# A change to a kernel

A Trainium2 kernel in raw Bass. Each change is traced through the code before it is run; then its result is given, and at the end why.

## The inputs

From the reference program:

~~~python
kernel_name = 'mk_seq_postln_d2_jaxref_r8_f668f7'
~~~

The reference program's inputs, by name, type and shape:

~~~text
L0_attn_inp: float32 [16, 256, 128]
L0_attn_W_in: float32 [128, 512]
L0_attn_conv_w: float32 [4, 1, 256]
L0_attn_conv_b: float32 [256]
L0_attn_W_x: float32 [256, 32]
L0_attn_W_dt: float32 [256, 256]
L0_attn_b_dt: float32 [256]
L0_attn_W_out: float32 [256, 128]
L0_attn_A: float32 [256, 16]
L0_attn_D: float32 [256]
L0_ffn_w_gate: float32 [352, 128]
L0_ffn_w_up: float32 [352, 128]
L0_ffn_w_down: float32 [128, 352]
L1_attn_Wq: float32 [128, 128]
L1_attn_Wk: float32 [128, 128]
L1_attn_Wv: float32 [128, 128]
L1_attn_Wo: float32 [128, 128]
L1_attn_lambda_q1: float32 [8]
L1_attn_lambda_k1: float32 [8]
L1_attn_lambda_q2: float32 [8]
L1_attn_lambda_k2: float32 [8]
L1_attn_ln_w: float32 [16]
L1_attn_ln_b: float32 [16]
L1_ffn_k0: bool [256, 512]
L1_ffn_k1: bool [512, 512]
L1_ffn_k2: bool [512, 128]
L1_ffn_s0: float32 []
L1_ffn_s1: float32 []
L1_ffn_s2: float32 []
~~~

## The kernel

This version passes the check below. Parts that the changes do not touch are left out, as marked.

~~~python
import math
from contextlib import ExitStack
import concourse.bass as bass
from concourse import mybir
ALU = mybir.AluOpType
ACT = mybir.ActivationFunctionType
AX = mybir.AxisListType
F32 = mybir.dt.float32
BF16 = mybir.dt.bfloat16
I32 = mybir.dt.int32
U8 = mybir.dt.uint8
P = 128
BATCH, SEQ, DM = 16, 256, 128
TILES = BATCH * SEQ // P
GT = 4
GTOK = GT * P
GROUPS = TILES // GT
# ... lines 18 to 26 left out
MAMBA_COLS, MAMBA_N = layout([
    ("w_in", 2 * DI), ("w_x", CH * 2 * NS), ("w_dt", CH * DI), ("w_out", CH * DM),
    ("conv_r", TAPS * DI), ("conv_b", CH), ("b_dt", CH), ("skip", CH), ("decay", CH * NS),
])
HID = 352
QB = 16
FFN_N = 2 * 3 * DM + HID
ATT_COLS, ATT_N = layout([
    ("wqkv", 3 * DM), ("wo", DM), ("cos", 2 * DM), ("sin", 2 * DM), ("lam", 32), ("lnwc", 1), ("lnbc", 1),
])
HEADS = 8
ATT_RING = 3
STACK, MAX_ROW = 72, 96
KB_N = (2 + 4) * 512 + 4 * DM
LAMBDA_INIT = 0.8 - 0.6 * math.exp(-0.3 * 12)
def wait(eng, sem, value):
    if not (isinstance(value, int) and value <= 0):
        eng.wait_ge(sem, value)
def min_group(a, b):
    return min(a, b) if isinstance(a, int) else a
class Ctx:
    pass
def layer_norm_stats(dve, nc, r, stats, mv, veps, chain, base):
    tiles = r.shape[1]
    for j in range(tiles):
        last = nc.vector.bn_stats(stats[:, j, :], r[:, j, :])
    last.then_inc(chain, 1)
    dve.wait_ge(chain, base + 1)
    nc.vector.tensor_copy(veps[:, 0:1], stats[:, 0, 0:1])
    for j in range(tiles):
        last = nc.vector.bn_aggr(mv[:, j, :], stats[:, j, :])
    last.then_inc(chain, 1)
    dve.wait_ge(chain, base + 2)
def normalize_tiles(nc, out, r, mv, rstd, done):
    for j in range(r.shape[1]):
# ... lines 62 to 67 stand in the diff
    LAG = 4
    NQ, QS = 4, NS // 4
    POOL_C = [c == 1 and s % 3 != 1 for s in range(NS) for c in range(CH)]
    SKIP_AT = 14
    ctx = ExitStack()
    with ctx:
        def sb(name, shape, dt=F32):
            return ctx.enter_context(nc.sbuf_tensor("m_" + name, shape, dt))
        def ps(name, shape, dt=F32):
            return ctx.enter_context(nc.psum_tensor("m_" + name, shape, dt))
        def sem(name):
            return ctx.enter_context(nc.semaphore("m_" + name))
# ... lines 80 to 84 left out
        ident = k.ident[:]
# ... lines 86 to 105 left out
        stats = sb("stats", [P, GT, 6])
        mv = sb("mv", [P, GT, 2])
        veps = sb("veps", [P, GT])
        rstd = sb("rstd", [P, GT])
# ... lines 110 to 144 left out
        r_ready = sem("r_ready")
        stat_chain = sem("stat_chain")
        rstd_ready = sem("rstd_ready")
        norm_chain = sem("norm_chain")
# ... lines 149 to 156 left out
        def _(sp):
            for m in range(GROUPS):
                sp.wait_ge(bc_took, m + 1)
                sp.dma_start(k.bcd[m % 2], bcs[:]).then_inc(bc_out, 16)
                sp.wait_ge(bc_out, 16 * (m + 1))
                for q in range(NQ):
                    last = 2 * QS * (q + 1)
                    wait(sp, drive_ready, UNITS * (m - 1) + last)
                    sp.dma_start(Bt[:, QS * q:QS * q + QS, :], dram_rows(m, QS * q)).then_inc(b_in[q], 16)
                    if m:
                        wait(sp, hcd_ready, on_dve(m - 1, last))
                        wait(sp, hcp_ready, on_pool(m - 1, last))
                    sp.dma_start(Ct[:, QS * q:QS * q + QS, :], dram_rows(m, NS + QS * q)).then_inc(c_in[q], 16)
        @block.vector
        def _(dve):
            def scan(n, i):
# ... lines 173 to 184 left out
                nc.vector.tensor_tensor_scan(out, dA[g % RA][:].rearrange("p a b -> p (a b)"), dBu[:, g % RD],
                                             0.0, ALU.mult, ALU.add).then_inc(scan_ready, 1)
            def times_c(n, i):
# ... lines 188 to 193 left out
                nc.vector.tensor_tensor(hC[:, g % RH], hS[:, s % RS] if c else hP[:], Ct[:, s],
                                        ALU.mult).then_inc(hcd_ready, 1)
            def drive_factor(m, c):
                dve.wait_ge(delta_ready, CH * m + c + 1)
                nc.vector.tensor_tensor(du[:, m % 2, c], delta[:, m % 2, c], u[:, m % 2, c],
                                        ALU.mult).then_inc(du_ready, 1)
            def leave(m):
                dve.wait_ge(acc_done, UNITS * (m + 1))
                dve.wait_ge(gate_ready, m + 1)
                for c in range(CH):
                    nc.vector.tensor_tensor(yg[:, c], yac[c][:], gate[:, c], ALU.mult).then_inc(y_step, 1)
            def residual(m):
                dve.wait_ge(out_ready, m + 1)
                nc.vector.scalar_tensor_tensor(
                    out=r[:].rearrange("p a b -> p (a b)"),
                    in0=k.x_all[:, GT * m:GT * m + GT, :].rearrange("p a b -> p (a b)"), scalar=2.0,
                    in1=pp[1][:], op0=ALU.mult, op1=ALU.add).then_inc(r_ready, 1)
            def stat(m):
                dve.wait_ge(r_ready, m + 1)
                layer_norm_stats(dve, nc, r, stats, mv, veps, stat_chain, 3 * m)
                nc.vector.tensor_scalar(veps[:], mv[:, :, 1], LN_EPS, None, ALU.add).then_inc(stat_chain, 1)
            def normalize(m):
                dve.wait_ge(rstd_ready, m + 1)
                normalize_tiles(nc, k.x_all[:, GT * m:GT * m + GT, :], r, mv, rstd, norm_chain)
            nc.vector.memset(xT[:], 0.0).then_inc(zeros_ready, 1)
            dve.wait_ge(k.ident_loaded, 16)
            nc.vector.tensor_scalar(center[:], ident, -1.0 / DM, None, ALU.add).then_inc(center_ready, 1)
            for a in dA:
                nc.vector.memset(a[:], 0.0).then_inc(zeros_ready, 1)
            dve.wait_ge(k.mprm_loaded, 16)
            dve.wait_ge(wz_ready, 1)
            for t in range(TAPS):
                nc.vector.tensor_tensor(wk[:, t], pp[1][:, 0:DI], conv_r[:, DI * t:DI * t + DI],
# ... lines 227 to 232 stand in the diff
            for n in range(GROUPS + 1):
                for i in range(UNITS):
                    if n < GROUPS:
                        scan(n, i)
                        if i and not POOL_C[i - 1]:
# ... lines 238 to 243 stand in the diff
                        stat(n - 1)
                    if i in (27, 28) and n + 1 < GROUPS:
                        drive_factor(n + 1, i - 27)
                    if i == 30 and n >= 1:
                        normalize(n - 1)
                if n < GROUPS and not POOL_C[UNITS - 1]:
                    times_c(n, UNITS - 1)
            dve.wait_ge(norm_chain, GROUPS)
        @block.scalar
        def _(act):
# ... lines 254 to 260 left out
            def silus(m):
                for c in range(CH):
                    act.wait_ge(conv_done, CH * m + c + 1)
                    wait(act, y_step, CH * (m - 1))
                    nc.scalar.activation(u[:, m % 2, c], pp[c][:], ACT.Silu,
                                         bias=conv_b[:, c:c + 1]).then_inc(u_ready, 1)
# ... lines 267 to 275 left out
            def softplus(m, c, step):
                src = pp[1 - c]
                if step == 0:
                    act.wait_ge(dt_done, CH * m + c + 1)
                    wait(act, delta_ready, CH * (m - 1) + c + 1)
                    nc.scalar.activation(sp_r[:, c], src[:], ACT.Relu, bias=b_dt[:, c:c + 1]).then_inc(sp_step, 1)
                elif step == 1:
                    nc.scalar.activation(sp_a[:, c], src[:], ACT.Abs, bias=b_dt[:, c:c + 1]).then_inc(sp_step, 1)
                else:
                    act.wait_ge(sp_step, 7 * m + 3 * c + 2)
                    nc.scalar.activation(sp_a[:, c], sp_a[:, c], ACT.Exp, scale=-1.0).then_inc(sp_step, 1)
            def log(m):
                act.wait_ge(sp_step, 7 * m + 6)
                nc.scalar.activation(sp_a[:].rearrange("p a b -> p (a b)"), sp_a[:].rearrange("p a b -> p (a b)"),
                                     ACT.Ln, bias=1.0).then_inc(sp_step, 1)
            def decays(n, i):
# ... lines 292 to 296 left out
                nc.scalar.activation(dA[g % RA][:, :, 1:SEQ],
                                     delta[:, n % 2, c].rearrange("p (a b) -> p a b", a=2)[:, :, 1:SEQ],
                                     ACT.Exp, scale=decay[:, NS * c + s:NS * c + s + 1]).then_inc(decay_ready, 1)
            def step(m, i):
# ... lines 301 to 312 left out
                if i == 31 and m + 1 < GROUPS:
# ... lines 314 to 322 left out
            for n in range(GROUPS):
                for i in range(UNITS):
                    decays(n, i)
                    if n + 1 < GROUPS:
# ... lines 327 to 330 left out
        def _(pool):
            def sum_delta(m, c):
                pool.wait_ge(sp_step, 7 * m + 7)
                nc.gpsimd.tensor_tensor(delta[:, m % 2, c], sp_a[:, c], sp_r[:, c], ALU.add).then_inc(delta_ready, 1)
            def drive(n, i):
# ... lines 336 to 342 left out
                nc.gpsimd.tensor_tensor(dBu[:, g % RD], du[:, n % 2, c], Bt[:, s], ALU.mult).then_inc(drive_ready, 1)
            def times_c(n, i):
                s = i // CH
                g = UNITS * n + i
                pool.wait_ge(scan_ready, g + 1)
                pool.wait_ge(c_in[s // QS], 16 * (n + 1))
                wait(pool, acc_done, g - RH + 1)
# ... lines 350 to 355 stand in the diff
            for n in range(GROUPS + 1):
                for i in range(UNITS):
                    if n < GROUPS:
                        drive(n, i)
                    a, b = (n, i - LAG) if i >= LAG else (n - 1, UNITS + i - LAG)
                    if 0 <= a < GROUPS and POOL_C[b]:
# ... lines 362 to 367 stand in the diff
        @block.tensor
        def _(pe):
            def mm(out, lhsT, rhs, start=True, stop=True):
                return nc.tensor.matmul(out, lhsT, rhs, start=start, stop=stop)
            def turn_x(m):
                wait(pe, z_took, CH * (m - 1) + 1)
                for j in range(GT):
                    last = nc.tensor.transpose(pp[0][:, P * j:P * j + P], k.x_all[:, GT * m + j, :], ident)
# ... lines 376 to 382 left out
            def z_proj(m, c):
                if c == 0:
                    pe.wait_ge(sp_step, 7 * m + 5)
                else:
                    pe.wait_ge(sp_step, 7 * m + 2)
                    wait(pe, r_ready, m - 1)
# ... lines 389 to 402 left out
            def accumulate(n, i):
# ... lines 404 to 413 left out
                mm(yac[c][:], ident, hC[:, g % RH], s == 0, s == NS - 1).then_inc(acc_done, 1)
            def project_out(m):
                pe.wait_ge(y_step, CH * m + CH)
                pe.wait_ge(sp_step, 7 * min(m + 2, GROUPS - 1) + 2)
# ... lines 418 to 422 left out
            def step(m, i):
# ... lines 424 to 437 left out
                if i == 26 and m + 1 < GROUPS:
# ... lines 439 to 452 left out
            for n in range(GROUPS + 1):
                for i in range(UNITS):
                    if n < GROUPS:
                        accumulate(n, i)
                    if n + 1 < GROUPS:
                        step(n + 1, i)
                    if i == 16 and n >= 1:
# ... lines 460 to 468 stand in the diff
            return ctx.enter_context(nc.sbuf_tensor("f_" + name, shape, dt))
        def ps(name, shape, dt=F32):
# ... lines 471 to 488 stand in the diff
        xqT = sb("xqT", [P, GTOK])
# ... lines 490 to 500 stand in the diff
        th = [ps(f"th{i}", [P, 512]) for i in range(2)]
        dn = ps("dn", [P, GT, DM])
        w_turned = sem("w_turned")
        w_copied = sem("w_copied")
        x_turned = sem("x_turned")
        x_copied = sem("x_copied")
        up_ready = sem("up_ready")
        silu_ready = sem("silu_ready")
        hid_ready = sem("hid_ready")
# ... lines 510 to 516 stand in the diff
        def blocks(eng, body, first=-1):
            for n in range(first, 2):
                body(n)
            with eng.Fori(2, GROUPS - 1) as n:
                body(n)
            for n in range(GROUPS - 1, GROUPS + 2):
# ... lines 523 to 561 stand in the diff
            zeros, ones = (k.fill_dram[i:i + 1].unsqueeze(1) for i in range(2))
            n, w = MAX_ROW - STACK, 2 * HEADS * SEQ
            k.const_loads = 0
            for dst, src in [(t[STACK:MAX_ROW], zeros.broadcast_to([n, ATT_RING, w])) for t in (k.qs, k.ks)] + [
                    (k.ks[MAX_ROW:MAX_ROW + 3], ones.broadcast_to([3, ATT_RING, w]))]:
                sp.dma_start(dst.rearrange("p r m t -> p r (m t)"), src).then_inc(k.const_loaded, 16)
                k.const_loads += 1
            for slot in range(ATT_RING):
                sp.dma_start(k.vx[:, slot].rearrange("p t h c -> p t (h c)"),
                             k.vrow_dram.unsqueeze(1).broadcast_to([P, SEQ // P, HEADS * 32])).then_inc(k.const_loaded, 16)
# ... lines 572 to 627 stand in the diff
            blocks(pool, body, 0)
        @block.scalar
        def _(act):
            for n, dst in enumerate((wgT, wuT)):
                act.wait_ge(w_turned, n + 1)
                nc.scalar.activation(dst[:], (gp[0], up[0])[n][:, 0:HID], ACT.Copy).then_inc(w_copied, 1)
            act.wait_ge(w_turned, 3)
# ... lines 635 to 646 stand in the diff
                        wait(act, down_ready, GT * (n - 1) + j - 1)
                        src = th[j % 2][:, 0:len(HC) * P].rearrange("p (c t) -> p c t", c=len(HC))
                        full = len(HC) - 1
                        nc.scalar.activation(hqT[:, j % 2, 0:full], src[:, 0:full], ACT.Copy)
                        rows = HC[-1][1]
                        nc.scalar.activation(hqT[0:rows, j % 2, full], src[0:rows, full], ACT.Copy).then_inc(h_copied, 1)
                if has(n, 1):
                    act.wait_ge(x_turned, n + 2)
                    wait(act, up_ready, GT * (n + 1))
                    nc.scalar.activation(xqT[:], tx[:], ACT.Copy).then_inc(x_copied, 1)
            blocks(act, body)
        @block.tensor
# ... lines 659 to 665 stand in the diff
                    last = nc.tensor.transpose(dst[:, at:at + rows], wq[0:rows, a:a + DM], ident[0:rows, 0:rows])
                last.then_inc(w_turned, 1)
            for c, (at, rows) in enumerate(HC):
                a = 2 * len(HC) * DM + at
                last = nc.tensor.transpose(tx[0:rows, P * c:P * c + P], wq[:, a:a + rows], ident)
            last.then_inc(w_turned, 1)
            pe.wait_ge(w_copied, 3)
            def body(n):
                if has(n, 0):
                    pe.wait_ge(x_copied, n + 1)
                    for j in range(GT):
                        wait(pe, silu_ready, GT * n + j - 1)
                        wait(pe, hid_ready, GT * n + j - 1)
                        xt = xqT[:, P * j:P * j + P]
                        nc.tensor.matmul(gp[j % 2][:, 0:HID], xt, wgT[:], start=True, stop=True)
                        nc.tensor.matmul(up[j % 2][:, 0:HID], xt, wuT[:], start=True, stop=True).then_inc(up_ready, 1)
# ... lines 682 to 689 stand in the diff
                            last = nc.tensor.transpose(th[j % 2][0:rows, at:at + P], hq[:, j, at:at + rows], ident)
                        last.then_inc(h_turned, 1)
                    def down(j):
# ... lines 693 to 701 stand in the diff
                        down(j)
# ... lines 703 to 709 stand in the diff
            blocks(pe, body)
def attention_phase(nc, k):
    NH, HD, MAPS, VW = HEADS, 8, 2 * HEADS, 16
    TS = SEQ // P
    ROWS, MROW = STACK, MAX_ROW
# ... lines 715 to 720 left out
    ctx = ExitStack()
    with ctx:
        def sb(name, shape, dt=F32):
            return ctx.enter_context(nc.sbuf_tensor("a_" + name, shape, dt))
        def ps(name, shape, dt=F32):
            return ctx.enter_context(nc.psum_tensor("a_" + name, shape, dt))
        def sem(name):
            return ctx.enter_context(nc.semaphore("a_" + name))
        prm, qs, ks = k.aprm, k.qs, k.ks
# ... lines 730 to 739 left out
        wo_w = sb("wo_w", [P, DM])
# ... lines 741 to 767 left out
        stats = sb("stats", [P, TS, 6])
        mv = sb("mv", [P, TS, 2])
        veps = sb("veps", [P, TS])
        rstd = sb("rstd", [P, TS])
# ... lines 772 to 811 left out
        r_ready = sem("r_ready")
        stat_chain = sem("stat_chain")
        rstd_ready = sem("rstd_ready")
        norm_chain = sem("norm_chain")
# ... lines 816 to 824 left out
        def has(n, lag):
            return not isinstance(n, int) or 0 <= n + lag < BATCH
        block = ctx.enter_context(nc.Block())
        @block.sync
        def _(sp):
            def body(n, slot):
                m, s = n + 2, (slot + 2) % RING
                if has(n, 2):
                    sp.wait_ge(split_p, 2 * m + 2)
                    for i in range(2):
                        sp.dma_start(k.parts[i].rearrange("a p t -> p a t"), part[:, :, i, :]).then_inc(parts_out, 16)
                    sp.wait_ge(parts_out, 32 * m + 32)
                    q3 = k.parts[0].rearrange("a (d m) t -> (a d) (m t)", m=MAPS)
                    k3 = k.parts[1].rearrange("a (d m) t -> d a (m t)", m=MAPS)
                    sp.dma_start(qs[0:ROWS, s].rearrange("r m t -> r (m t)"),
                                 q3.unsqueeze(1).broadcast_to([3 * HD, 3, MAPS * SEQ])).then_inc(q_in, 16)
                    for a in range(3):
                        sp.dma_start(ks[24 * a:24 * a + 24, s].rearrange("r m t -> r (m t)"), k3).then_inc(q_in, 16)
                if has(n, 1):
                    sp.wait_ge(nmT_ready, n + 2)
# ... lines 845 to 849 left out
        def _(dve):
# ... lines 851 to 854 left out
            nc.vector.tensor_tensor(lam4[:], lam[:, 0:4:2, :], lam[:, 1:4:2, :], ALU.mult).then_inc(lam_chain, 1)
            dve.wait_ge(lam_chain, 1)
            nc.vector.tensor_reduce(lam2[:], lam4[:], AX.X, ALU.add).then_inc(lam_chain, 1)
            nc.vector.tensor_scalar(wo_w[:], wo, col("lnwc"), 1.0 - LAM0, ALU.mult, ALU.mult).then_inc(const_ready, 1)
            dve.wait_ge(const_ready, 2)
            nc.vector.tensor_scalar(lnb[:], lnb[:], col("lnbc"), None, ALU.mult).then_inc(const_ready, 1)
            dve.wait_ge(lam_chain, 3)
            nc.vector.scalar_tensor_tensor(out=neg_lam[:], in0=lam2[:, 0:1], scalar=-1.0, in1=lam2[:, 1:2],
                                           op0=ALU.mult, op1=ALU.add).then_inc(lam_chain, 1)
            dve.wait_ge(lam_chain, 4)
            nc.vector.tensor_scalar(neg_lam[:], neg_lam[:], -LAM0, None, ALU.add).then_inc(lam_chain, 1)
# ... lines 866 to 875 left out
            def split_max(n):
# ... lines 877 to 882 left out
                nc.vector.tensor_tensor(nmr[:, 0], nm[:], nmp[:, :, 0], ALU.subtract).then_inc(nm_chain, 1)
# ... lines 884 to 886 left out
                nc.vector.tensor_tensor(nmr[:, 1], nmr[:, 0], nmp[:, :, 1], ALU.subtract).then_inc(nm_chain, 1)
                dve.wait_ge(nm_chain, b + 4)
                nc.vector.tensor_copy(nmp[:, :, 2], nmr[:, 1]).then_inc(nm_chain, 1)
            def leave(m, g):
                dve.wait_ge(pv_turned, HG * m + g + 1)
                src = pv[g][:].rearrange("p e t -> p (e t)").rearrange("p (a b) -> p a b", b=32)
                nc.vector.reciprocal(rec[:, g], src[:, :, VW]).then_inc(left, 1)
                dve.wait_ge(left, 4 * m + 2 * g + 1)
                nc.vector.tensor_tensor(av[:, :, g].rearrange("p q e (j v) -> p q (e j) v", v=VW),
                                        src[:, :, 0:VW].rearrange("p (q a) v -> p q a v", q=TS),
                                        rec[:, g].rearrange("p (q a) -> p q a", q=TS).unsqueeze(3).broadcast_to(
                                            [P, TS, GM, VW]), ALU.mult).then_inc(left, 1)
            def difference(m):
# ... lines 900 to 902 left out
                nc.vector.scalar_tensor_tensor(out=o[:].rearrange("p (a j) v -> p a (j v)", j=GH), in0=pairs[:, :, 1],
                                               scalar=neg_lam[:, 0:1], in1=pairs[:, :, 0],
                                               op0=ALU.mult, op1=ALU.add).then_inc(o_ready, 1)
            def mean_square(m):
                dve.wait_ge(osq_ready, m + 1)
                wait(dve, rms_chain, 2 * m)
                nc.vector.tensor_reduce(ms[:], osq[:], AX.X, ALU.add).then_inc(ms_ready, 1)
            def head_norm(m):
                dve.wait_ge(rms_chain, 2 * m + 2)
                wait(dve, o_turned, m)
                nc.vector.tensor_tensor(on[:].rearrange("p q (h v) -> p (q h) v", v=VW), o[:],
                                        rms[:].unsqueeze(2).broadcast_to([P, TS * NH, VW]), ALU.mult).then_inc(on_ready, 1)
            def residual(m):
                wait(dve, norm_chain, m)
                dve.wait_ge(out_done, m + 1)
                nc.vector.tensor_tensor(r[:], k.x_all[:, bass.ds(TS * m, TS), :],
                                        ma[:, 0:SEQ].rearrange("p (a b) -> p a b", a=TS), ALU.add).then_inc(r_ready, 1)
                dve.wait_ge(r_ready, m + 1)
                layer_norm_stats(dve, nc, r, stats, mv, veps, stat_chain, 3 * m)
                nc.vector.tensor_scalar(veps[:], mv[:, :, 1], LN_EPS, None, ALU.add).then_inc(stat_chain, 1)
# ... lines 923 to 947 left out
        def _(pool):
# ... lines 949 to 954 left out
            def rotate(m, s):
# ... lines 956 to 963 left out
                for h in range(2):
                    for t in range(TS):
                        dst = rs[:, t].rearrange("p (a two c) -> p a two c", two=2, c=MAPS)[:, :, h]
                        src = qk[:, t].rearrange("p (a two c) -> p a two c", two=2, c=MAPS)[:, :, 1 - h]
# ... lines 968 to 1014 left out
        def _(act):
# ... lines 1016 to 1069 left out
        def _(pe):
            ident = k.ident[:]
# ... lines 1072 to 1176 left out
def mlp_phase(nc, k, out):
    F = 512
    FC = F // P
    ctx = ExitStack()
    with ctx:
        def sb(name, shape, dt=F32):
            return ctx.enter_context(nc.sbuf_tensor("b_" + name, shape, dt))
        def ps(name, shape, dt=F32):
            return ctx.enter_context(nc.psum_tensor("b_" + name, shape, dt))
        def sem(name):
            return ctx.enter_context(nc.semaphore("b_" + name))
        class Split:
            def __init__(self, name, chunks, ring, slots):
                self.chunks, self.ring = chunks, ring
                self.full = sb(name + "_full", [P, ring, GTOK])
                self.rest = sb(name + "_rest", [P, ring, GTOK])
                self.parts = sb(name + "_parts", [P, slots, chunks, 3, GTOK], BF16)
                self.full_ready, self.high_ready, self.rest_ready, self.middle_ready, self.low_ready = (
                    sem(f"{name}_{x}") for x in ("full", "high", "rest", "middle", "low"))
        kb, scl = k.kb, k.scl
# ... lines 1197 to 1202 left out
        X, H1, H2 = Split("x", 1, 1, 2), Split("h1", FC, 2, 2), Split("h2", FC, 2, 2)
        r = sb("r", [P, GT, DM])
        stats = sb("stats", [P, GT, 6])
        mv = sb("mv", [P, GT, 2])
        veps = sb("veps", [P, GT])
        rstd = sb("rstd", [P, GT])
# ... lines 1209 to 1218 left out
        r_ready = sem("r_ready")
        stat_chain = sem("stat_chain")
        rstd_ready = sem("rstd_ready")
        norm_chain = sem("norm_chain")
# ... lines 1223 to 1233 left out
        def has(n, lag):
            return not isinstance(n, int) or 0 <= n + lag < GROUPS
# ... lines 1236 to 1249 left out
        def _(sp):
            dst = out.rearrange("b (j p) d -> p (b j) d", p=P)
            def body(n, p):
                if has(n, -2):
                    m = n - 2
                    sp.wait_ge(norm_chain, m + 1)
                    sp.dma_start(dst[:, bass.ds(GT * m, GT), :], k.x_all[:, bass.ds(GT * m, GT), :]).then_inc(stored, 16)
            blocks(sp, body)
            sp.wait_ge(stored, 16 * GROUPS)
        @block.vector
        def _(dve):
            dve.wait_ge(k.kbits_loaded, 32)
            nc.vector.tensor_scalar(w01[:, 0:F], kb[:, F:2 * F], 2.0, -1.0, ALU.mult, ALU.add).then_inc(w_ready, 1)
            nc.vector.tensor_scalar(w0b[:], kb[:, 0:F], 2.0, -1.0, ALU.mult, ALU.add).then_inc(w_ready, 1)
            nc.vector.tensor_scalar(scl2[:], scl[:, 0:2], 2.0, None, ALU.mult).then_inc(w_ready, 1)
            dve.wait_ge(w_ready, 3)
            nc.vector.tensor_tensor(w0, w0, w0b[:], ALU.subtract).then_inc(w_ready, 1)
            def low(tile):
                s, m, p, c, i = tile
                dve.wait_ge(s.middle_ready, i + 1)
                nc.vector.tensor_tensor(part_tile(s, p, c, 2), rest_tile(s, c), part_tile(s, p, c, 1),
                                        ALU.subtract).then_inc(s.low_ready, 1)
            def body(n, p):
                if has(n, 2):
                    wait(dve, x_turned, n + 2)
                    nc.vector.tensor_scalar(xin[:], k.x_all[:, bass.ds(GT * (n + 2), GT), :], 1.0, None,
                                            ALU.mult).then_inc(x_ready, 1)
                if isinstance(n, int) and n == -2:
                    nc.vector.tensor_scalar(w01[:, F:], kb[:, 2 * F:], 2.0, -1.0, ALU.mult, ALU.add).then_inc(w_ready, 1)
                for i in range(len(TILES_OF_BLOCK)):
# ... lines 1280 to 1283 left out
                    if tile and tile[0] is H2:
                        _, m, _, c, at = tile
# ... lines 1286 to 1293 left out
                    if i == 0 and has(n, -2):
                        m = n - 2
                        wait(dve, norm_chain, m)
                        dve.wait_ge(out_done, m + 1)
                        nc.vector.scalar_tensor_tensor(
                            out=r[:].rearrange("p a b -> p (a b)"), in0=op[:].rearrange("p a b -> p (a b)"),
                            scalar=scl[:, 2:3], in1=k.x_all[:, bass.ds(GT * m, GT), :].rearrange("p a b -> p (a b)"),
                            op0=ALU.mult, op1=ALU.add).then_inc(r_ready, 1)
                    if i == 3 and has(n, -2):
                        m = n - 2
                        dve.wait_ge(r_ready, m + 1)
                        layer_norm_stats(dve, nc, r, stats, mv, veps, stat_chain, 3 * m)
                        nc.vector.tensor_scalar(veps[:], mv[:, :, 1], LN_EPS, None, ALU.add).then_inc(stat_chain, 1)
            blocks(dve, body)
        @block.gpsimd
        def _(pool):
            def body(n, p):
                for i in range(len(TILES_OF_BLOCK)):
                    if i == 4 and has(n, -2):
                        pool.wait_ge(stat_chain, 3 * (n - 2) + 3)
                        nc.gpsimd.tensor_tensor(rstd[:], veps[:], k.neg_half[:, 0:GT], ALU.pow).then_inc(rstd_ready, 1)
                    tile = late(n, p, i, 0)
                    if tile:
# ... lines 1317 to 1319 left out
                        nc.gpsimd.tensor_tensor(rest_tile(s, c), full_tile(s, c), part_tile(s, q, c, 0),
                                                ALU.subtract).then_inc(s.rest_ready, 1)
            blocks(pool, body)
        @block.scalar
        def _(act):
            act.wait_ge(w_ready, 3)
            def high(tile):
                s, m, p, c, at = tile
                if s is H1:
                    act.wait_ge(h1_done, at + 1)
                    wait(act, H1.rest_ready, at - H1.ring + 1)
                    nc.scalar.activation(full_tile(H1, c), gp[c % 2][:], ACT.Relu,
                                         scale=scl2[:, 0:1]).then_inc(H1.full_ready, 1)
                    wait(act, h2_done, FC * (m - 1))
                elif s is X:
                    act.wait_ge(x_turned, m + 1)
                    wait(act, X.rest_ready, m)
                    nc.scalar.activation(full_tile(X, c), tp[:], ACT.Copy).then_inc(X.full_ready, 1)
# ... lines 1338 to 1342 left out
            def middle(tile):
# ... lines 1344 to 1356 left out
        def _(pe):
            pe.wait_ge(w_ready, 4)
            ident = k.ident[:]
            def mm(out, lhsT, rhs, start=True, stop=True):
                return nc.tensor.matmul(out, lhsT, rhs, start=start, stop=stop)
            def layer1(m, p, chunks):
                pe.wait_ge(X.low_ready, m + 1)
                for f in chunks:
                    wait(pe, H1.full_ready, FC * m + f - 1)
                    for a in range(3):
                        last = mm(gp[f % 2][:], w0[:, P * f:P * f + P], part_tile(X, p, 0, a), a == 0, a == 2)
# ... lines 1368 to 1377 left out
            def layer3(m, p):
                pe.wait_ge(H2.low_ready, FC * m + FC)
                wait(pe, r_ready, m)
                for j in range(GT):
                    for c in range(FC):
                        for a in range(3):
                            last = mm(op[:, j], part_tile(H2, p, c, a)[:, P * j:P * j + P], w2[:, DM * c:DM * c + DM],
                                      c == 0 and a == 0, c == FC - 1 and a == 2)
                last.then_inc(out_done, 1)
            def body(n, p):
                if has(n, 1):
                    layer1(n + 1, 1 - p, (0, 1))
                if has(n, 0):
                    if isinstance(n, int) and n == 0:
                        pe.wait_ge(w_ready, 5)
                    layer2(n, p, 0)
                if has(n, 2):
                    m = n + 2
                    pe.wait_ge(x_ready, m + 1)
                    wait(pe, X.full_ready, m)
                    for j in range(GT):
                        last = nc.tensor.transpose(tp[:, P * j:P * j + P], xin[:, j], ident)
# ... lines 1400 to 1410 left out
def build(nc, io, out):
    ctx = ExitStack()
    with ctx:
        k = Ctx()
        def sb(name, shape, dt=F32):
            return ctx.enter_context(nc.sbuf_tensor(name, shape, dt))
        k.x_all = sb("x_all", [P, TILES, DM])
        k.mprm = sb("mprm", [P, MAMBA_N])
# ... lines 1419 to 1428 stand in the diff
        with nc.Block() as block:
            @block.sync
            def _(sp):
                x = io["x"].rearrange("b (j p) d -> p (b j) d", p=P)
# ... lines 1433 to 1440 stand in the diff
        k.scl = sb("scl", [P, 3])
        k.qs = sb("qs", [P, ATT_RING, 2 * HEADS, SEQ], BF16)
        k.ks = sb("ks", [P, ATT_RING, 2 * HEADS, SEQ], BF16)
        k.vx = sb("vx", [P, ATT_RING, SEQ // P, HEADS, 32])
        ffn_phase(nc, k)
        attention_phase(nc, k)
        mlp_phase(nc, k, out)
def kernel(**inputs):
# ... lines 1449 to 1474 left out
    fprm = np.zeros((P, FFN_N), np.float32)
    for n, name in enumerate(("w_gate", "w_up")):
        w = np.zeros((3 * P, DM), np.float32)
        w[0:HID] = i["L0_ffn_" + name]
        fprm[:, n * 3 * DM:(n + 1) * 3 * DM] = chunks(w)
    fprm[:, 6 * DM:] = i["L0_ffn_w_down"]
    a = "L1_attn_"
    def by_dim(w):
        return w.T.reshape(DM, 16, 8).transpose(0, 2, 1).reshape(DM, DM)
# ... lines 1484 to 1488 left out
    ablocks = {
# ... lines 1490 to 1493 left out
        "lnwc": np.tile(i[a + "ln_w"], HEADS).reshape(DM, 1), "lnbc": np.tile(i[a + "ln_b"], HEADS).reshape(DM, 1),
    }
    vrow = np.zeros((1, HEADS, 32), np.float32)
    vrow[0, :, 16] = 1
    vrow = vrow.reshape(1, HEADS * 32)
    f = "L1_ffn_"
    k0, k1, k2 = (i[f + n] for n in ("k0", "k1", "k2"))
    arrays = {
        "x": np.ascontiguousarray(i["L0_attn_inp"]),
        "mprm": pack(MAMBA_COLS, MAMBA_N, mblocks),
        "ident": np.eye(P, dtype=np.float32),
        "identb": np.eye(P, dtype=bf16),
        "fprm": fprm,
# ... lines 1507 to 1513 left out
    io = {n: nc.dram_tensor("in_" + n, v.shape, _mybir.dt.from_np(v.dtype), kind="ExternalInput").ap()
# ... lines 1515 to 1519 left out
~~~

## The check

Each version is built for the chip and then run in the instruction-level simulator with its race detector on. The run must end, and the outputs must be finite and agree with the reference within bounds. A version can fail by a data race, a semaphore race, a deadlock, NaN or inf, wrong values, a read of memory that it has not written, or a refusal by the build. The simulator fills memory that was never written with NaN and refuses most reads of bytes that still belong to an earlier tile.

## Change 1, to the kernel above

~~~diff
--- before.py
+++ after.py
@@ -62,6 +62,51 @@
         last = nc.vector.tensor_scalar(out[:, j, :], r[:, j, :], mv[:, j, 0:1], rstd[:, j:j + 1],
                                        ALU.subtract, ALU.mult)
     last.then_inc(done, 1)
+class Quant:
+    def __init__(self, sb, sem, name, nb, inplace=None):
+        self.nb = nb
+        self.scale = sb(name + "_scale", [P, nb])
+        self.inv = sb(name + "_inv", [P, nb])
+        self.magic = sb(name + "_magic", [P, nb, QB])
+        if inplace is None:
+            self.xs, self.q, self.out = (sb(f"{name}_{x}", [P, nb, QB])[:] for x in ("xs", "q", "out"))
+        else:
+            self.xs = self.q = self.out = inplace
+        self.front, self.absolute, self.middle, self.back = (
+            sem(f"{name}_{x}") for x in ("front", "absolute", "middle", "back"))
+def quant_scale(nc, dve, k, q, src, m):
+    b = 6 * m
+    if not (isinstance(m, int) and m == 0):
+        dve.wait_ge(q.back, m)
+        nc.vector.tensor_copy(q.inv[:, 0:1], k.neg_half[:, 0:1])
+    nc.vector.tensor_reduce(q.scale[:], src, AX.X, ALU.max, apply_absolute_value=True).then_inc(q.front, 1)
+    dve.wait_ge(q.front, b + 1)
+    nc.vector.tensor_scalar(q.scale[:], q.scale[:], 1.0 / 6.0, 1e-12, ALU.mult, ALU.max).then_inc(q.front, 1)
+    dve.wait_ge(q.front, b + 2)
+    nc.vector.reciprocal(q.inv[:], q.scale[:]).then_inc(q.front, 1)
+    dve.wait_ge(q.front, b + 3)
+    nc.vector.tensor_scalar(q.inv[:], q.inv[:], 1.0 - 2.0 ** -22, None, ALU.mult).then_inc(q.front, 1)
+    dve.wait_ge(q.front, b + 4)
+    nc.vector.tensor_tensor(q.xs, src, q.inv[:].unsqueeze(2).broadcast_to([P, q.nb, QB]),
+                            ALU.mult).then_inc(q.front, 1)
+def quant_abs(nc, dve, q, m):
+    dve.wait_ge(q.front, 6 * m + 5)
+    nc.vector.tensor_scalar(q.magic[:].bitcast(I32), q.xs.bitcast(I32), 0x7FFFFFFF, None,
+                            ALU.bitwise_and).then_inc(q.absolute, 1)
+def quant_magic(nc, dve, q, m):
+    dve.wait_ge(q.absolute, m + 1)
+    nc.vector.tensor_scalar(q.magic[:], q.magic[:], 1.0, 2.0 ** 22 + 2.0, ALU.max, ALU.mult).then_inc(q.front, 1)
+def quant_middle(nc, pool, q, m):
+    pool.wait_ge(q.front, 6 * m + 6)
+    nc.gpsimd.tensor_tensor(q.q, q.xs, q.magic[:], ALU.add).then_inc(q.middle, 1)
+    pool.wait_ge(q.middle, 2 * m + 1)
+    nc.gpsimd.tensor_tensor(q.q, q.q, q.magic[:], ALU.subtract).then_inc(q.middle, 1)
+def quant_back(nc, dve, q, m):
+    dve.wait_ge(q.middle, 2 * m + 2)
+    nc.vector.tensor_tensor(q.out, q.q, q.scale[:].unsqueeze(2).broadcast_to([P, q.nb, QB]),
+                            ALU.mult).then_inc(q.back, 1)
+def ffn_blocks(k, m):
+    return k.x_all[:, bass.ds(GT * m, GT), :].rearrange("p a (b e) -> p (a b) e", e=QB)
 def mamba_phase(nc, k):
     UNITS = CH * NS
     RA, RD, RH, RS = 3, 8, 8, 4
@@ -227,6 +272,11 @@
                                         ALU.mult).then_inc(wk_ready, 1)
             for c in range(CH):
                 nc.vector.tensor_scalar(diag[:, c], ident, skip[:, c:c + 1], None, ALU.mult).then_inc(diag_ready, 1)
+            dve.wait_ge(k.fprm_loaded, 16)
+            quant_scale(nc, dve, k, k.qw, k.wts[:].rearrange("p (b e) -> p b e", e=QB), 0)
+            quant_abs(nc, dve, k.qw, 0)
+            quant_magic(nc, dve, k.qw, 0)
+            quant_back(nc, dve, k.qw, 0)
             for c in range(CH):
                 drive_factor(0, c)
             dve.wait_ge(k.x_loaded, 16)
@@ -238,6 +288,10 @@
                             times_c(n, i - 1)
                     if i == 1 and n >= 1:
                         leave(n - 1)
+                        if n == GROUPS:
+                            quant_scale(nc, dve, k, k.qx, ffn_blocks(k, 0), 0)
+                            quant_abs(nc, dve, k.qx, 0)
+                            quant_magic(nc, dve, k.qx, 0)
                     if i == 21 and n >= 1:
                         residual(n - 1)
                     if i == 23 and n >= 1:
@@ -350,6 +404,7 @@
                 nc.gpsimd.tensor_tensor(hC[:, g % RH], hS[:, s % RS], Ct[:, s], ALU.mult).then_inc(hcp_ready, 1)
             nc.gpsimd.memset(k.neg_half[:], -0.5).then_inc(half_ready, 1)
             pool.wait_ge(half_ready, 1)
+            quant_middle(nc, pool, k.qw, 0)
             for c in range(CH):
                 sum_delta(0, c)
             pool.wait_ge(k.x_loaded, 16)
@@ -362,6 +417,8 @@
                         times_c(a, b)
                     if i in (26, 27) and n + 1 < GROUPS:
                         sum_delta(n + 1, i - 26)
+                    if n == GROUPS and i == 28:
+                        quant_middle(nc, pool, k.qx, 0)
                     if i == 29 and n >= 1:
                         pool.wait_ge(stat_chain, 3 * (n - 1) + 3)
                         nc.gpsimd.tensor_tensor(rstd[:], veps[:], k.neg_half[:, 0:GT], ALU.pow).then_inc(rstd_ready, 1)
@@ -460,9 +517,7 @@
                         project_out(n - 1)
 def ffn_phase(nc, k):
     HB = HID // QB
-    XB = DM // QB
     HC = [(c * P, min(P, HID - c * P)) for c in range((HID + P - 1) // P)]
-    WN = 2 * len(HC) * DM + HID
     ctx = ExitStack()
     with ctx:
         def sb(name, shape, dt=F32):
@@ -471,18 +526,8 @@
             return ctx.enter_context(nc.psum_tensor("f_" + name, shape, dt))
         def sem(name):
             return ctx.enter_context(nc.semaphore("f_" + name))
-        class Quant:
-            def __init__(self, name, nb):
-                self.nb = nb
-                self.scale = sb(name + "_scale", [P, nb])
-                self.inv = sb(name + "_inv", [P, nb])
-                self.xs = sb(name + "_xs", [P, nb, QB])
-                self.magic = sb(name + "_magic", [P, nb, QB])
-                self.q = sb(name + "_q", [P, nb, QB])
-                self.out = sb(name + "_out", [P, nb, QB])
-                self.front, self.middle, self.back = (sem(f"{name}_{x}") for x in ("front", "middle", "back"))
-        wts = sb("wts", [P, WN])
-        qw, qx, qh = Quant("qw", WN // QB), Quant("qx", GT * XB), Quant("qh", GT * HB)
+        qw, qx = k.qw, k.qx
+        qh = Quant(sb, sem, "qh", GT * HB)
         wgT = sb("wgT", [P, HID])
         wuT = sb("wuT", [P, HID])
         wdT = sb("wdT", [P, len(HC), DM])
@@ -490,11 +535,11 @@
         sg = sb("sg", [P, GT, HID])
         hid = sb("hid", [P, GT, HID])
         hqT = sb("hqT", [P, 2, len(HC), P])
-        r = sb("r", [P, GT, DM])
         stats = sb("stats", [P, GT, 6])
         mv = sb("mv", [P, GT, 2])
         veps = sb("veps", [P, GT])
         rstd = sb("rstd", [P, GT])
+        shift = sb("shift", [P, GT])
         gp = [ps(f"gp{i}", [P, 512]) for i in range(2)]
         up = [ps(f"up{i}", [P, 512]) for i in range(2)]
         tx = ps("tx", [P, 512])
@@ -510,7 +555,7 @@
         h_turned = sem("h_turned")
         h_copied = sem("h_copied")
         down_ready = sem("down_ready")
-        r_ready = sem("r_ready")
+        shift_ready = sem("shift_ready")
         stat_chain = sem("stat_chain")
         rstd_ready = sem("rstd_ready")
         norm_chain = sem("norm_chain")
@@ -523,39 +568,10 @@
                 body(n)
         def has(n, lag):
             return not isinstance(n, int) or 0 <= n + lag < GROUPS
-        def quant_front(dve, q, src, m):
-            b = 7 * m
-            if not (isinstance(m, int) and m == 0):
-                dve.wait_ge(q.back, m)
-                nc.vector.tensor_copy(q.inv[:, 0:1], k.neg_half[:, 0:1])
-            nc.vector.tensor_reduce(q.scale[:], src, AX.X, ALU.max, apply_absolute_value=True).then_inc(q.front, 1)
-            dve.wait_ge(q.front, b + 1)
-            nc.vector.tensor_scalar(q.scale[:], q.scale[:], 1.0 / 6.0, 1e-12, ALU.mult, ALU.max).then_inc(q.front, 1)
-            dve.wait_ge(q.front, b + 2)
-            nc.vector.reciprocal(q.inv[:], q.scale[:]).then_inc(q.front, 1)
-            dve.wait_ge(q.front, b + 3)
-            nc.vector.tensor_scalar(q.inv[:], q.inv[:], 1.0 - 2.0 ** -22, None, ALU.mult).then_inc(q.front, 1)
-            dve.wait_ge(q.front, b + 4)
-            nc.vector.tensor_tensor(q.xs[:], src, q.inv[:].unsqueeze(2).broadcast_to([P, q.nb, QB]),
-                                    ALU.mult).then_inc(q.front, 1)
-            dve.wait_ge(q.front, b + 5)
-            nc.vector.tensor_scalar(q.magic[:].bitcast(I32), q.xs[:].bitcast(I32), 0x7F800000, None,
-                                    ALU.bitwise_and).then_inc(q.front, 1)
-            dve.wait_ge(q.front, b + 6)
-            nc.vector.tensor_scalar(q.magic[:], q.magic[:], 1.0, 1.5 * 2.0 ** 22, ALU.max, ALU.mult).then_inc(q.front, 1)
-        def quant_middle(pool, q, m):
-            pool.wait_ge(q.front, 7 * m + 7)
-            nc.gpsimd.tensor_tensor(q.q[:], q.xs[:], q.magic[:], ALU.add).then_inc(q.middle, 1)
-            pool.wait_ge(q.middle, 2 * m + 1)
-            nc.gpsimd.tensor_tensor(q.q[:], q.q[:], q.magic[:], ALU.subtract).then_inc(q.middle, 1)
-        def quant_back(dve, q, m):
-            dve.wait_ge(q.middle, 2 * m + 2)
-            nc.vector.tensor_tensor(q.out[:], q.q[:], q.scale[:].unsqueeze(2).broadcast_to([P, q.nb, QB]),
-                                    ALU.mult).then_inc(q.back, 1)
         block = ctx.enter_context(nc.Block())
         @block.sync
         def _(sp):
-            sp.dma_start(wts[:], k.fprm_dram).then_inc(k.fprm_loaded, 16)
+            sp.dma_start(k.identb[:], k.identb_dram).then_inc(k.identb_loaded, 16)
             sp.dma_start(k.aprm[:], k.aprm_dram).then_inc(k.aprm_loaded, 16)
             sp.dma_start(k.kb[:], k.kbits_dram).then_inc(k.kbits_loaded, 16)
             sp.dma_start(k.scl[:], k.scl_dram).then_inc(k.kbits_loaded, 16)
@@ -572,56 +588,51 @@
                 k.const_loads += 1
         @block.vector
         def _(dve):
-            def x_blocks(m):
-                return k.x_all[:, bass.ds(GT * m, GT), :].rearrange("p a (b e) -> p (a b) e", e=QB)
-            quant_front(dve, qx, x_blocks(0), 0)
-            dve.wait_ge(k.fprm_loaded, 16)
-            quant_front(dve, qw, wts[:].rearrange("p (b e) -> p b e", e=QB), 0)
-            quant_back(dve, qx, 0)
-            quant_back(dve, qw, 0)
+            quant_back(nc, dve, qx, 0)
             def hidden(n, j):
                 if has(n, 0):
                     dve.wait_ge(silu_ready, GT * n + j + 1)
                     nc.vector.tensor_tensor(hid[:, j], sg[:, j], up[j % 2][:, 0:HID], ALU.mult).then_inc(hid_ready, 1)
             def body(n):
                 if has(n, 1):
-                    quant_front(dve, qx, x_blocks(n + 1), n + 1)
+                    quant_scale(nc, dve, k, qx, ffn_blocks(k, n + 1), n + 1)
                 hidden(n, 0)
+                if has(n, 1):
+                    quant_magic(nc, dve, qx, n + 1)
+                hidden(n, 1)
+                hidden(n, 2)
+                hidden(n, 3)
                 if has(n, -1):
-                    wait(dve, h_turned, 4 * (n - 1))
-                    quant_back(dve, qh, n - 1)
-                hidden(n, 1)
+                    wait(dve, h_turned, GT * (n - 1))
+                    quant_back(nc, dve, qh, n - 1)
                 if has(n, -2):
                     m = n - 2
                     dve.wait_ge(rstd_ready, m + 1)
-                    normalize_tiles(nc, k.x_all[:, bass.ds(GT * m, GT), :], r, mv, rstd, norm_chain)
-                hidden(n, 2)
-                hidden(n, 3)
+                    nc.vector.scalar_tensor_tensor(out=shift[:], in0=mv[:, :, 0], scalar=-1.0, in1=rstd[:],
+                                                   op0=ALU.mult, op1=ALU.mult).then_inc(shift_ready, 1)
                 if has(n, 0):
                     dve.wait_ge(hid_ready, GT * n + GT)
-                    quant_front(dve, qh, hid[:].rearrange("p a (b e) -> p (a b) e", e=QB), n)
+                    quant_scale(nc, dve, k, qh, hid[:].rearrange("p a (b e) -> p (a b) e", e=QB), n)
                 if has(n, 1):
                     wait(dve, x_turned, n + 1)
-                    quant_back(dve, qx, n + 1)
+                    quant_back(nc, dve, qx, n + 1)
+                if has(n, 0):
+                    quant_magic(nc, dve, qh, n)
                 if has(n, -1):
                     m = n - 1
                     wait(dve, norm_chain, m)
                     dve.wait_ge(down_ready, GT * m + GT)
-                    nc.vector.tensor_tensor(r[:], k.x_all[:, bass.ds(GT * m, GT), :], dn[:], ALU.add).then_inc(r_ready, 1)
-                    dve.wait_ge(r_ready, m + 1)
-                    layer_norm_stats(dve, nc, r, stats, mv, veps, stat_chain, 3 * m)
+                    layer_norm_stats(dve, nc, dn, stats, mv, veps, stat_chain, 3 * m)
                     nc.vector.tensor_scalar(veps[:], mv[:, :, 1], LN_EPS, None, ALU.add).then_inc(stat_chain, 1)
             blocks(dve, body, 0)
             dve.wait_ge(norm_chain, GROUPS)
         @block.gpsimd
         def _(pool):
-            quant_middle(pool, qx, 0)
-            quant_middle(pool, qw, 0)
             def body(n):
                 if has(n, 1):
-                    quant_middle(pool, qx, n + 1)
+                    quant_middle(nc, pool, qx, n + 1)
                 if has(n, 0):
-                    quant_middle(pool, qh, n)
+                    quant_middle(nc, pool, qh, n)
                 if has(n, -1):
                     pool.wait_ge(stat_chain, 3 * (n - 1) + 3)
                     nc.gpsimd.tensor_tensor(rstd[:], veps[:], k.neg_half[:, 0:GT], ALU.pow).then_inc(rstd_ready, 1)
@@ -635,12 +646,26 @@
             for c, (_, rows) in enumerate(HC):
                 last = nc.scalar.activation(wdT[0:rows, c, :], tx[0:rows, P * c:P * c + P], ACT.Copy)
             last.then_inc(w_copied, 1)
+            def absolute(q, m):
+                act.wait_ge(q.front, 6 * m + 5)
+                nc.scalar.activation(q.magic[:], q.xs, ACT.Abs).then_inc(q.absolute, 1)
             def body(n):
                 if has(n, 0):
                     for j in range(GT):
                         act.wait_ge(up_ready, GT * n + j + 1)
                         wait(act, hid_ready, GT * (n - 1) + j + 1)
                         nc.scalar.activation(sg[:, j], gp[j % 2][:, 0:HID], ACT.Silu).then_inc(silu_ready, 1)
+                        if j == 0 and has(n, 1):
+                            absolute(qx, n + 1)
+                if has(n, -2):
+                    m = n - 2
+                    act.wait_ge(shift_ready, m + 1)
+                    for j in range(GT):
+                        last = nc.scalar.activation(k.x_all[:, bass.ds(GT * m + j, 1), :].rearrange("p a b -> p (a b)"),
+                                                    dn[:, j], ACT.Identity, scale=rstd[:, j:j + 1], bias=shift[:, j:j + 1])
+                    last.then_inc(norm_chain, 1)
+                if has(n, 0):
+                    absolute(qh, n)
                 if has(n, -1):
                     for j in range(GT):
                         act.wait_ge(h_turned, GT * (n - 1) + j + 1)
@@ -659,7 +684,7 @@
         def _(pe):
             ident = k.ident[:]
             pe.wait_ge(qw.back, 1)
-            wq = qw.out[:].rearrange("p b e -> p (b e)")
+            wq = qw.out.rearrange("p b e -> p (b e)")
             for n, dst in enumerate((gp[0], up[0])):
                 for c, (at, rows) in enumerate(HC):
                     a = (len(HC) * n + c) * DM
@@ -682,8 +707,7 @@
                 if has(n, -1):
                     m = n - 1
                     pe.wait_ge(qh.back, m + 1)
-                    hq = qh.out[:].rearrange("p (a b) e -> p a (b e)", a=GT)
-                    wait(pe, r_ready, m)
+                    hq = qh.out.rearrange("p (a b) e -> p a (b e)", a=GT)
                     def turn(j):
                         wait(pe, h_copied, GT * m + j - 1)
                         for at, rows in HC:
@@ -693,9 +717,13 @@
                         pe.wait_ge(h_copied, GT * m + j + 1)
                         for c, (_, rows) in enumerate(HC):
                             last = nc.tensor.matmul(dn[:, j], hqT[0:rows, j % 2, c], wdT[0:rows, c],
-                                                    start=(c == 0), stop=(c == len(HC) - 1))
+                                                    start=False, stop=(j == GT - 1 and c == len(HC) - 1))
                         last.then_inc(down_ready, 1)
                     turn(0)
+                    wait(pe, norm_chain, m)
+                    nc.tensor.matmul(dn[:].rearrange("p a b -> p (a b)"), ident,
+                                     k.x_all[:, bass.ds(GT * m, GT), :].rearrange("p a b -> p (a b)"),
+                                     start=True, stop=False)
                     for j in range(GT):
                         if j + 1 < GT:
                             turn(j + 1)
@@ -703,7 +731,7 @@
                 if has(n, 1):
                     pe.wait_ge(qx.back, n + 2)
                     wait(pe, x_copied, n + 1)
-                    xq = qx.out[:].rearrange("p (a b) e -> p a (b e)", a=GT)
+                    xq = qx.out.rearrange("p (a b) e -> p a (b e)", a=GT)
                     for j in range(GT):
                         last = nc.tensor.transpose(tx[:, P * j:P * j + P], xq[:, j], ident)
                     last.then_inc(x_turned, 1)
@@ -1419,10 +1447,15 @@
         k.neg_half = sb("neg_half", [P, 32])
         k.ident = sb("ident", [P, P])
         k.identb = sb("identb", [P, P], BF16)
+        k.wts = sb("wts", [P, FFN_N])
+        def sem(name):
+            return ctx.enter_context(nc.semaphore(name))
+        k.qw = Quant(sb, sem, "qw", FFN_N // QB, k.wts[:].rearrange("p (b e) -> p b e", e=QB))
+        k.qx = Quant(sb, sem, "qx", GT * DM // QB)
         k.bcd = nc.dram_tensor("bcd", [2, 2 * NS, GTOK], F32, kind="Internal").ap()
         k.parts = nc.dram_tensor("parts", [2, 3, P, SEQ], BF16, kind="Internal").ap()
-        k.fprm_dram, k.aprm_dram, k.kbits_dram, k.scl_dram, k.fill_dram, k.vrow_dram = (
-            io[n] for n in ("fprm", "aprm", "kbits", "scl", "fill", "vrow"))
+        k.fprm_dram, k.aprm_dram, k.kbits_dram, k.scl_dram, k.fill_dram, k.vrow_dram, k.identb_dram = (
+            io[n] for n in ("fprm", "aprm", "kbits", "scl", "fill", "vrow", "identb"))
         (k.x0_loaded, k.x_loaded, k.mprm_loaded, k.ident_loaded, k.identb_loaded, k.fprm_loaded, k.aprm_loaded,
          k.kbits_loaded, k.const_loaded) = (ctx.enter_context(nc.semaphore(n + "_loaded"))
                             for n in ("x0", "x", "mprm", "ident", "identb", "fprm", "aprm", "kbits", "const"))
@@ -1433,8 +1466,8 @@
                 sp.dma_start(k.x_all[:, 0:GT], x[:, 0:GT]).then_inc(k.x0_loaded, 16)
                 sp.dma_start(k.ident[:], io["ident"]).then_inc(k.ident_loaded, 16)
                 sp.dma_start(k.mprm[:], io["mprm"]).then_inc(k.mprm_loaded, 16)
+                sp.dma_start(k.wts[:], k.fprm_dram).then_inc(k.fprm_loaded, 16)
                 sp.dma_start(k.x_all[:, GT:], x[:, GT:]).then_inc(k.x_loaded, 16)
-                sp.dma_start(k.identb[:], io["identb"]).then_inc(k.identb_loaded, 16)
         mamba_phase(nc, k)
         k.aprm = sb("aprm", [P, ATT_N])
         k.kb = sb("kb", [P, KB_N], U8)
~~~

### Trace

1. Hunks in order.
- Module level: `Quant`, `quant_scale`, `quant_abs`, `quant_magic`, `quant_middle`, `quant_back` and `ffn_blocks`. `front` now counts 6 per round, there is a new `absolute`, and the constant is `2.0 ** 22 + 2.0`.
- Mamba DVE: full quantisation of `k.qw` before the loop; scale, abs and magic of `k.qx` at n = GROUPS, i = 1. Mamba Pool: the two middles.
- FFN allocation: `r` goes, `shift` and `shift_ready` arrive, and only `qh` stays local.
- FFN SP: loads `identb`, no longer `wts`.
- FFN DVE: reordered, with `shift` in place of normalize and statistics taken on `dn`.
- FFN ACT: `absolute`, and Identity from `dn` into `x_all`.
- FFN PE: an identity matmul seeds `dn` with x, and the down matmuls use `start=False`.
- Build: `wts`, `qw` and `qx` become persistent, and the `fprm` load moves earlier.

2. `front` counts. Reduce, scale, reciprocal, shrink and xs give 6m+1 to 6m+5; magic gives 6m+6. Abs waits 6m+5, magic waits `absolute` m+1, middle waits 6m+6. For m=1 these are 11, 2 and 12. `qx.absolute` gets 1 from DVE in mamba, already waited there by `quant_magic`, then ACT's increments from m=1. ACT's m=1 increment needs `front` 11, which DVE reaches only in the FFN phase. No wait can be met by the wrong increment.

3. In-place `qw`. `xs = q = out = wts`. Each step reads and writes the same elements, and a wait separates consecutive steps: `front` 5 before abs, `front` 6 before Pool, `middle` 1 between the Pool pair, `middle` 2 before back. The load is waited by `k.fprm_loaded, 16`. FFN_N = 768+352 = 1120 = 70·16, the old WN. PE waits `qw.back` 1.

4. Can the early `qw` work deadlock? Pool increments `half_ready`, waits for it, then waits `qw.front` 6. DVE reaches that after `ident_loaded`, `mprm_loaded`, `wz_ready` and `diag_ready` work. Pool's next outputs are `sum_delta`, needed by `drive_factor(0, c)`, which stands after `quant_back` on DVE. No printed DVE wait before the quantisation needs Pool.

5. `qx` round 0 at n=8, i=1 reads `x_all[:, 0:4]`, written by `normalize(0)` at n=1, i=30 on the same engine. The Trainium skill warns that DVE program order alone does not make a read-after-write safe. Here `leave(7)` has just waited `acc_done` UNITS·8; those accumulations consumed DVE products issued long after normalize(0). The chain through PE orders the read. Pool's middle at i=28 waits `front` 6, and nothing later in mamba writes block 0.

6. Does the new constant round correctly? For a=|xs|<1, M = 2^22+2, and x+M ≥ 2^22+1 stays in the 0.5-ulp binade. For 1≤a<2, M−a ≥ 2^22+1, ulp 0.5. For [2,4), M−a ≥ 2^23+2, ulp 1. For [4,6], M > 2^24, ulp 2. These are the e2m1 steps. M's parity now varies, so an exact tie could break differently, but the factor 1−2^-22 puts ties just below the midpoint: 1.25 becomes slightly less, and M plus that goes down for either parity. Block maxima: a just under 6 gives M = 25165830 and sum M+6, so 6. Just below a binade top, for example a = 4−9·2^-22, M is about 2^24−1 and the sum rounds to 2^24+2, giving 3 in place of 4. That is a window of a few ulps per binade, not a structured value, so a rare single-element slip at most.

7. FFN walk, body(0). DVE: `quant_scale(qx, 1)` waits `back` 1, given by `quant_back(qx, 0)` before the loop. `hidden(0,0)` needs ACT silu j=0. ACT then does `absolute(qx,1)` on `front` 11, already issued. `quant_magic` follows, then hidden 1 to 3. ACT `absolute(qh,0)` waits `front` 5 from `quant_scale(qh, 0)`, which needs only `hid_ready` 4. No cycle.

8. Middle trip, n=4. DVE `quant_back(qh,3)` needs `h_turned` 12 (PE body 3) and `middle` 8 (Pool body 3). Shift for m=2 needs `rstd_ready` 3 (Pool body 3). ACT normalises m=2, making `norm_chain` 3. PE: `qh.back` 4, `turn(0)`, then `wait(pe, norm_chain, 3)`, seed, downs. Downs need `h_copied`, which ACT issues after `absolute(qh,4)`; that needs `quant_scale(qh,4)`, placed before DVE's `down_ready` 16 wait. DVE `quant_back(qx,5)` needs `x_turned` 5 (PE body 3) and Pool's middle for round 5. All dependencies point backwards.

9. Last trips. n=8: down and stats for m=7, shift and norm for m=6. n=9: shift and norm for m=7, so `norm_chain` reaches 8, matching DVE's final wait. ACT's `blocks` runs to GROUPS+1 = 9, so the last norm is issued.

10. `dn` sharing. It is 4·128·4 = 2048 B, one bank. Seed m waits `norm_chain` m, so ACT's reads of m−1 are complete. ACT reads m after `shift_ready`, hence after DVE statistics. DVE reads after `down_ready` 4m+4, with PE matmuls completing in order. No two engines overlap in the bank. The old `r_ready` wait on PE is replaced by this stronger one.

11. Accumulation flags. The seed has `start=True` over all 512 columns; per the Trainium skill's PSUM page it clears the bank's bits, overwrites, and sets the bits of its columns. Downs with `start=False` then add. `turn(j+1)` transposes go to `th`, another bank. Result x + down; DVE's removed add is covered. Operands: ident [128,128] and x [128,512], both in SBUF, legal.

12. Normalisation: rstd·dn + (−mean·rstd) equals the old form. `mv` is read after `stat_chain` +2. `shift` for m is overwritten only after DVE waited `norm_chain` m; `rstd` is overwritten after `stat_chain` 3m+3, behind the same wait. ACT writes `x_all` block m after PE's seed read, by `down_ready`.

13. Magic and xs reuse. ACT writes `magic` for m+1 after `front` 6(m+1)+5, reached only past DVE's `q.back` wait, so Pool has finished. `qx.out` overwrite waits `x_turned`, `qh.out` waits `h_turned` GT·(n−1). Both hold.

14. `identb` is now loaded in the FFN phase, ahead of attention; its uses and wait are in left-out lines. No printed mamba line uses it.

15. Space. Persistent growth: `wts` 4480, `qw` 280+280+4480, `qx` 4·2048+256, in all 17968 B. Mamba already holds `Bt` and `Ct`, rings and doubled delta/u/du, so it is the tight phase, but its allocations are mostly left out and the total cannot be formed.

16. Weighing. No ordering, count or value fault is certain. The riskiest access is PE's seed overwrite of `dn`, closed by `wait(pe, norm_chain, m)`. What remains is mamba's unseen SBUF total, then the rare rounding window. The forecast is a pass.

Verdict before the run: it passes the check (chance of passing: 80 in 100).

### Result

The version passed the check. It also gave the right result on a Trainium2 chip.

## Why change 1 passed

A near version failed with a data race:

~~~text
RaceCondition: Single-core race (core 0)
WRITE(qx_xs) without proper synchronization with prior op READ(qx_xs) which is Activation instruction #375, but this WRITE is only synchronized with Activation instructions through #369.
Prior Instruction I-5074 : ACT Activation wait:S[qx_front]>=5 out=[dt.float32@qx_magic_set:[[512, 128], [1, 512]]] in=[dt.float32@qx_xs_set:[[512, 128], [1, 512]], 0, 1, 0] func=ActivationFunctionType.Abs  update:S[qx_absolute]++1
[cut]
~~~

From that version to this one:

~~~diff
--- before.py
+++ after.py
@@ -658,6 +658,4 @@
                         if j == 0 and has(n, 1):
                             absolute(qx, n + 1)
-                elif has(n, 1):
-                    absolute(qx, n + 1)
                 if has(n, -2):
                     m = n - 2
@@ -720,5 +718,5 @@
                         for c, (_, rows) in enumerate(HC):
                             last = nc.tensor.matmul(dn[:, j], hqT[0:rows, j % 2, c], wdT[0:rows, c],
-                                                    start=False, stop=(c == len(HC) - 1))
+                                                    start=False, stop=(j == GT - 1 and c == len(HC) - 1))
                         last.then_inc(down_ready, 1)
                     turn(0)
~~~

`qx` round 0 is split across phases. In mamba, DVE runs `quant_scale`, `quant_abs` and `quant_magic` for m=0. In the FFN phase, ACT takes over the abs through `absolute(qx, n + 1)`. ACT's loop starts at body(-1), where `has(n, 1)` is true and n+1 is 0. The passing version issues `absolute` only under `has(n, 0)` with `if j == 0 and has(n, 1):`, so ACT covers m=1 to 7. With DVE's own increment, `qx.absolute` receives eight, one per round. Each `dve.wait_ge(q.absolute, m + 1)` in `quant_magic` then proves that ACT's read of `xs` for that round is complete before DVE's next round overwrites it.

The near version added `elif has(n, 1): absolute(qx, n + 1)`. At n=-1 that repeats round 0: its wait is 6·0+5, the message's `S[qx_front]>=5`. This ninth increment puts the count one ahead, and the extra read of `qx_xs` has no waiter of its own. The flagged WRITE is likely the `tensor_tensor` into `q.xs` of a later `quant_scale`; the message does not print it. The rule, from code and message: an overwrite needs a wait that covers the other engine's read. The `stop` edit has no part in this race.

The trace in hindsight. Step 2 decided it: "`qx.absolute` gets 1 from DVE in mamba" plus ACT's increments from m=1, one per round, eight in all. That is the count the near version broke. Step 7 began at body(0) and did not walk ACT's body(-1), where the near version fails. The 17968 bytes, the 2048-byte bank and the n=4 values (`h_turned` 12, `middle` 8, `down_ready` 16) hold. Steps 14 and 15 rested on left-out lines; the pass settles the space doubt. The rounding window of step 6 exists by arithmetic (3 in place of 4), and the result shows only that the tested inputs stayed within bounds.

To carry over. When the first round of a pipelined step moves to an earlier phase and another engine takes the later rounds, walk that engine's prologue trip (here n=-1) and count its increments per round, because one repeated round adds an unwaited read and puts every later wait one ahead.
